# A change to a kernel

A Trainium2 kernel in Tile for eight cores. Each change is traced through the code before it is run; then its result is given, and at the end why.

## The reference

~~~python
import numpy as np
import jax
import jax.numpy as jnp
def _softmax(x, axis=-1):
    return jax.nn.softmax(x, axis=axis)
def _gelu(x):
    return jax.nn.gelu(x, approximate=True)
def _silu(x):
    return jax.nn.silu(x)
def _sigmoid(x):
    return jax.nn.sigmoid(x)
def _layernorm(x, axis=-1, eps=1e-05):
    m = jnp.mean(x, axis=axis, keepdims=True)
    v = jnp.var(x, axis=axis, keepdims=True)
    return (x - m) / jnp.sqrt(v + eps)
def _scatter_add(tgt, idx, src, axis=0):
    return tgt.at[idx].add(src)
def _segment_sum(src, seg, n):
    return jax.ops.segment_sum(src, seg, n)
kernel_name = 'mk_seq_postln_d1_jaxref_r4_a0f94d'
def setup_float32(seed: int=0):
    np.random.seed(seed)
    _w = jnp.asarray
    def _L0_attn_setup():
        import math
        import jax, jax.numpy as jnp
        import numpy as np
        D = 256
        NH = 16
        DH = D // NH
        def _rope(q, k, base=10000.0):
            half = q.shape[-1] // 2
            freqs = jnp.arange(half, dtype=q.dtype) / half
            theta = 1.0 / base ** freqs
            t = jnp.arange(q.shape[-2], dtype=q.dtype)
            ang = t[:, None] * theta[None, :]
            cos = jnp.cos(ang)[None, None, :, :]
            sin = jnp.sin(ang)[None, None, :, :]
            def rot(x):
                x1, x2 = (x[..., :half], x[..., half:])
                return jnp.concatenate([x1 * cos - x2 * sin, x1 * sin + x2 * cos], axis=-1)
            return (rot(q), rot(k))
        key = jax.random.key(0)
        k1, k2, k3 = jax.random.split(key, 3)
        x = jax.random.normal(k1, (2, 512, D), dtype=jnp.float32)
        s = 1.0 / math.sqrt(D)
        W_qkv = jax.random.normal(k2, (D, 3 * D), dtype=jnp.float32) * s
        W_o = jax.random.normal(k3, (D, D), dtype=jnp.float32) * s
        return {'x': x, 'W_qkv': W_qkv, 'W_o': W_o}
    _L0_attn_in = _L0_attn_setup()
    def _L0_ffn_setup():
        import jax, jax.numpy as jnp
        import numpy as np
        IN_DIM = 256
        OUT_DIM = 256
        NUM_EXPERTS = 8
        TOP_K = 2
        key = jax.random.key(0)
        ks = jax.random.split(key, 5)
        s = 1.0 / np.sqrt(IN_DIM)
        x = jax.random.normal(ks[0], (4, 512, IN_DIM), dtype=jnp.float32)
        Wg = jax.random.uniform(ks[1], (IN_DIM, NUM_EXPERTS), jnp.float32, -s, s)
        bg = jnp.zeros((NUM_EXPERTS,), jnp.float32)
        We = jax.random.uniform(ks[2], (NUM_EXPERTS, OUT_DIM, IN_DIM), jnp.float32, -s, s)
        be = jax.random.uniform(ks[3], (NUM_EXPERTS, OUT_DIM), jnp.float32, -s, s)
        return {'x': x, 'Wg': Wg, 'bg': bg, 'We': We, 'be': be}
    _L0_ffn_in = _L0_ffn_setup()
    _d = {'L0_attn_x': _L0_attn_in['x'], 'L0_attn_W_qkv': _L0_attn_in['W_qkv'], 'L0_attn_W_o': _L0_attn_in['W_o'], 'L0_ffn_Wg': _L0_ffn_in['Wg'], 'L0_ffn_bg': _L0_ffn_in['bg'], 'L0_ffn_We': _L0_ffn_in['We'], 'L0_ffn_be': _L0_ffn_in['be']}
    _x0 = _d['L0_attn_x']
    _d['L0_attn_x'] = jax.random.normal(jax.random.fold_in(jax.random.key(0), 1), (16, 1024, 256), dtype=_x0.dtype)
    del _x0
    return _d
def reference_float32(L0_attn_x, L0_attn_W_qkv, L0_attn_W_o, L0_ffn_Wg, L0_ffn_bg, L0_ffn_We, L0_ffn_be):
    def _L0_attn_ref(x, W_qkv, W_o):
        import math
        import jax, jax.numpy as jnp
        import numpy as np
        D = 256
        NH = 16
        DH = D // NH
        def _rope(q, k, base=10000.0):
            half = q.shape[-1] // 2
            freqs = jnp.arange(half, dtype=q.dtype) / half
            theta = 1.0 / base ** freqs
            t = jnp.arange(q.shape[-2], dtype=q.dtype)
            ang = t[:, None] * theta[None, :]
            cos = jnp.cos(ang)[None, None, :, :]
            sin = jnp.sin(ang)[None, None, :, :]
            def rot(x):
                x1, x2 = (x[..., :half], x[..., half:])
                return jnp.concatenate([x1 * cos - x2 * sin, x1 * sin + x2 * cos], axis=-1)
            return (rot(q), rot(k))
        B, T, d = x.shape
        qkv = x @ W_qkv
        q, k, v = jnp.split(qkv, 3, axis=-1)
        q = q.reshape(B, T, NH, DH).transpose(0, 2, 1, 3)
        k = k.reshape(B, T, NH, DH).transpose(0, 2, 1, 3)
        v = v.reshape(B, T, NH, DH).transpose(0, 2, 1, 3)
        q, k = _rope(q, k)
        att = jnp.einsum('bhtd,bhsd->bhts', q, k) / math.sqrt(DH)
        mask = jnp.triu(jnp.full((T, T), -jnp.inf, dtype=att.dtype), 1)
        att = att + mask
        w = jax.nn.softmax(att, axis=-1)
        y = jnp.einsum('bhts,bhsd->bhtd', w, v)
        y = y.transpose(0, 2, 1, 3).reshape(B, T, d)
        return y @ W_o
    def _L0_ffn_ref(x, Wg, bg, We, be):
        import jax, jax.numpy as jnp
        import numpy as np
        IN_DIM = 256
        OUT_DIM = 256
        NUM_EXPERTS = 8
        TOP_K = 2
        gate = jax.nn.softmax(x @ Wg + bg, axis=-1)
        topk_vals, topk_idx = jax.lax.top_k(gate, TOP_K)
        onehot = jax.nn.one_hot(topk_idx, NUM_EXPERTS, dtype=gate.dtype)
        gate_sparse = jnp.einsum('bsk,bske->bse', topk_vals, onehot)
        gate_sparse = gate_sparse / jnp.sum(gate_sparse, axis=-1, keepdims=True)
        y = jnp.einsum('bsi,eoi->bseo', x, We) + be[None, None, :, :].transpose(0, 1, 2, 3)
        out = jnp.einsum('bseo,bse->bso', y, gate_sparse)
        return out
    x = L0_attn_x
    x = _layernorm(x + _L0_attn_ref(x, L0_attn_W_qkv, L0_attn_W_o), axis=-1)
    x = _layernorm(x + _L0_ffn_ref(x, L0_ffn_Wg, L0_ffn_bg, L0_ffn_We, L0_ffn_be), axis=-1)
    return x
_drawn_inputs = setup_float32
def setup_float32(seed=0):
    import zlib
    import numpy as np
    out = dict(_drawn_inputs(seed))
    spreads = {'L0_ffn_bg': (0.0, 0.1)}
    factors = {}
    for name, (base, spread) in spreads.items():
        noise = np.random.default_rng([zlib.crc32(name.encode()), seed]).standard_normal(out[name].shape)
        drawn = base * np.exp(spread * noise) if base else spread * noise
        out[name] = jnp.asarray(drawn.astype(out[name].dtype))
    for name, factor in factors.items():
        out[name] = (out[name] * factor).astype(out[name].dtype)
    return out
def setup_inputs():
    return {k: jnp.asarray(v).astype(jnp.bfloat16) for k, v in setup_float32(0).items()}
def reference(**inputs):
    out = reference_float32(**{k: v.astype(jnp.float32) for k, v in inputs.items()})
    return jax.tree.map(lambda v: v.astype(jnp.bfloat16), out)
~~~

## The kernel

This version passes the check below. Lines that stand in the diff are not repeated here, as marked.

~~~python
import numpy as np
import ml_dtypes
import concourse.bass as bass
import concourse.tile as tile
from concourse import mybir
from concourse.mybir import ActivationFunctionType as AF
from concourse.mybir import AluOpType as ALU
BF = mybir.dt.bfloat16
F32 = mybir.dt.float32
NB, T, D, NH, NE = 2, 1024, 256, 16, 8
NT = T // 128
ET = mybir.EngineType
ORDERED = {ET.PE, ET.DVE, ET.Activation, ET.Pool}
def input_shard_spec():
    return {"L0_attn_x": (("core_a", "core_b", "hbm"), None, None)}
def _const_table():
    p = np.arange(128)
    d = p % 16
    theta = 1.0 / (10000.0 ** ((d // 2) / 8.0))
    ang = np.arange(T)[None, :] * theta[:, None]
    cos = np.cos(ang)
    sin = np.where(d % 2 == 0, -1.0, 1.0)[:, None] * np.sin(ang)
    ident = np.eye(128)
    small = ident
    even = ((p // 16) % 2 == 0).astype(np.float64)
    msk = np.stack([even, 1.0 - even], axis=1)
    return (
        np.concatenate([small, msk], axis=1).astype(ml_dtypes.bfloat16),
        np.concatenate([cos, sin], axis=1).astype(ml_dtypes.bfloat16),
    )
def kernel(tc, ins, outs):
    nc = tc.nc
    x_in, wqkv_in, wo_in = ins["L0_attn_x"], ins["L0_attn_W_qkv"], ins["L0_attn_W_o"]
    wg_in, bg_in, we_in, be_in = ins["L0_ffn_Wg"], ins["L0_ffn_bg"], ins["L0_ffn_We"], ins["L0_ffn_be"]
    out = outs[0]
    small_np, cs_np = _const_table()
    small_d = nc.inline_tensor(small_np, name="small_consts")
    cs_d = nc.inline_tensor(cs_np, name="rope_consts")
    PSUM = bass.MemoryType.PSUM
# ... lines 40 to 46 stand in the diff
    ):
        wq = cp.tile([128, 2, 768], BF, name="wqkv")
        wsw = cp.tile([128, 2, 512], BF, name="wsw")
        wpm = cp.tile([128, 2, 512], BF, name="wpm")
        sm = cp.tile([128, 128 + 2], BF, name="sm")
        cs = cp.tile([128, 2, T], BF, name="cs")
        wox = cp.tile([128, 2, 264], BF, name="wox")
        wo = wox[:, :, 0:256]
        wg = cp.tile([128, 2, NE], BF, name="wg")
        be = cp.tile([NE, D], BF, name="be")
        bgr = cp.tile([1, NE], BF, name="bgr")
        weT = cp.tile([128, 2, NE, D], BF, name="weT")
        xv = [x_in[b].rearrange("(t p) d -> p t d", p=128) for b in range(NB)]
        xs = {}
        for b, c in ((0, 0), (0, 1), (0, 2), (0, 3), (1, 0), (1, 1), (1, 2), (1, 3)):
            if c % 2 == 0:
                xt = pp.tile([128, 2, 2, D], BF, tag="p", name="x")
            xs[b, c] = xt[:, c % 2]
        we_nat = [pp.tile([128, 2, 2, D], BF, tag="p", name="we") for _ in range(4)]
        nc.sync.dma_start(out=xs[0, 0], in_=xv[0][:, 0:2, :])
        nc.scalar.dma_start(out=wq[:], in_=wqkv_in[:, :].rearrange("(k p) o -> p k o", p=128))
        nc.sync.dma_start(out=sm[:], in_=small_d[:, :])
        nc.scalar.dma_start(out=cs[:], in_=cs_d[:, :].rearrange("p (c t) -> p c t", c=2))
        for c in range(1, 4):
            nc.sync.dma_start(out=xs[0, c], in_=xv[0][:, 2 * c : 2 * c + 2, :])
        nc.sync.dma_start(out=wo, in_=wo_in[:, :].rearrange("(k p) o -> p k o", p=128))
        nc.sync.dma_start(out=wg[:], in_=wg_in[:, :].rearrange("(k p) e -> p k e", p=128))
        nc.sync.dma_start(out=be[:], in_=be_in[:, :])
        nc.sync.dma_start(out=bgr[:], in_=bg_in[:].unsqueeze(0))
        wev = we_in[:, :, :].rearrange("e (c p) i -> p e c i", p=128)
        for i in range(4):
            nc.sync.dma_start(out=we_nat[i][:], in_=wev[:, 2 * i : 2 * i + 2, :, :])
        for c in range(4):
            nc.sync.dma_start(out=xs[1, c], in_=xv[1][:, 2 * c : 2 * c + 2, :])
        ident = sm[:, 0:128]
        mskb = sm[:, 128:130]
        msk = cp.tile([128, 2], F32, name="msk")
        neg1 = cp.tile([128, 128], BF, name="neg1")
        warm = cp.tile([128, 1], F32, name="warm")
        mhalf = cp.tile([128, 1], F32, name="mhalf")
# ... lines 87 to 92 stand in the diff
        qT = [cp.tile([128, 2, T], BF, name=f"qT{b}") for b in range(NB)]
        kM = [[cp.tile([128, 2, T], BF, name=f"k{m}{b}") for m in range(2)] for b in range(NB)]
        va = [cp.tile([128, NT, NH, 17], BF, name=f"va{b}") for b in range(NB)]
        for b in range(NB):
            nc.gpsimd.memset(va[b][:, :, :, 16:17], 1.0)
        rden = cp.tile([128, NB * NT, NH], F32, name="rden")
        obuf = cp.tile([128, NB * NT, D], BF, name="obuf")
        every = dp.tile([8, NB * NT, 128, D], BF, name="every")
        wv = wq[:, :, 0:512].rearrange("p k (h s d) -> p k h s d", s=2, d=8)
        pv = wpm[:].rearrange("p k (h d s) -> p k h d s", s=2, d=8)
        sv = wsw[:].rearrange("p k (h d s) -> p k h d s", s=2, d=8)
        for k in range(2):
            for i in range(2):
                nc.vector.tensor_copy(pv[:, k, :, :, i], wv[:, k, :, i, :])
                nc.vector.tensor_copy(sv[:, k, :, :, i], wv[:, k, :, 1 - i, :])
        nc.vector.tensor_copy(msk[:], mskb)
        LAT, DLAT = 220.0, 130.0
        clk = dict(pe=0.0, dve=0.0, pool=0.0, act=0.0)
        bank = [0.0, 0.0]
        INF = float("inf")
        ents = []
        running = []
        nest = [0]
        class Ent:
            def __init__(self, gen, prio, long=False):
                self.gen, self.prio, self.alive = gen, prio, True
                self.nxt = next(gen)
                ents.append(self)
        def resume(e):
            running.append(e)
            try:
                e.nxt = next(e.gen)
            except StopIteration:
                e.alive = False
                ents.remove(e)
            running.remove(e)
        def fill_dve(until):
            if nest[0]:
                return
            nest[0] += 1
            while True:
                best = None
                for e in ents:
                    if e.nxt[0] == "dve" and e not in running:
                        st = max(clk["dve"], e.nxt[1])
                        if best is None or (st, e.prio()) < best[:2]:
                            best = (st, e.prio(), e)
                if best is None or best[0] + best[2].nxt[2] > until + 60:
                    break
                resume(best[2])
            nest[0] -= 1
        def dve(cost, after):
            fill_dve(after)
            clk["dve"] = max(clk["dve"], after) + cost
            return clk["dve"]
# ... lines 148 to 161 stand in the diff
        def qkv(b, c):
            early = b == 0 and c == 0
# ... lines 164 to 170 stand in the diff
                    nc.tensor.transpose(tp[:, k, i * 128 : (i + 1) * 128], xs[b, c][:, i, k * 128 : (k + 1) * 128], ident)
            t = pe(270)
            if early:
                nc.scalar.copy(xT[b][:, :, sl], tp[:])
                t += 700
            else:
                nc.vector.tensor_copy(xT[b][:, :, sl], tp[:])
                t = dve(330, t + LAT)
            free(bk, t)
            tx = t + LAT
            kr = wp.tile([128, 2, 256], BF, tag="kr", name="kr", bufs=2)
            raws = []
            tk = [0.0, 0.0]
            for s in range(2):
                for h in range(2 if double else 1):
                    yield "pe", tx, 270.0, True
                    ps, bk = mtile([128, 2, 256], F32, "ab")
                    for v in range(2):
                        w, g = ((wpm, wsw)[v], h) if double else (wpm, v)
                        col = s * 256 + g * 128
                        if v:
                            yield "pe", 0.0, 270.0, False
                        for k in range(2):
                            nc.tensor.matmul(ps[:, v, :], lhsT=w[:, k, col : col + 128], rhs=xT[b][:, k, sl], start=k == 0, stop=k == 1)
                        t = pe(265)
                    if double:
                        tt = wp.tile([128, 2, 256], BF, tag="rt", name="rt", bufs=3)
                        t = dve(600, t + LAT)
                        nc.vector.tensor_tensor(out=tt[:], in0=ps[:], in1=cs[:, :, sl], op=ALU.mult)
                        free(bk, t)
                        dst = kr[:, h, :] if s else qT[b][:, h, sl]
                        eng.tensor_tensor(out=dst, in0=tt[:, 0, :], in1=tt[:, 1, :], op=ALU.add)
                        tk[s] = dve(200, t + DLAT) if early else pool(623, t + LAT)
                    else:
                        raw = wp.tile([128, 2, 256], BF, tag="raw", name="raw", bufs=4)
                        t = dve(600, t + LAT)
                        nc.vector.tensor_copy(raw[:], ps[:])
                        free(bk, t)
                        swp = wp.tile([128, 2, 256], BF, tag="swp", name="swp", bufs=4)
                        for i in range(2):
                            nc.sync.dma_start(out=swp[i::2], in_=raw[1 - i :: 2])
                        raws.append((raw, swp, t + 3500))
            yield "pe", tx, 270.0, True
            ps, bk = mtile([128, 2, 256], F32, "vp")
            for i in range(2):
                tt = 2 * c + i
                if i:
                    yield "pe", 0.0, 270.0, False
                for k in range(2):
                    nc.tensor.matmul(ps[:, i, :], lhsT=xT[b][:, k, tt * 128 : (tt + 1) * 128], rhs=wq[:, k, 512:768], start=k == 0, stop=k == 1)
                t = pe(265)
            t = dve(600, t + LAT)
            nc.vector.tensor_copy(va[b][:, 2 * c : 2 * c + 2, :, 0:16], ps[:].rearrange("p i (h d) -> p i h d", d=16))
            free(bk, t)
            for s, (raw, swp, ts) in enumerate(raws):
                tt = wp.tile([128, 2, 2, 256], BF, tag="rt2", name="rt2", bufs=2)
                for v, src in ((0, raw), (1, swp)):
                    yield "dve", ts if v else 0.0, 335.0
                    t = dve(335, ts if v else 0.0)
                    nc.vector.tensor_tensor(out=tt[:, v], in0=src[:], in1=cs[:, v : v + 1, sl].to_broadcast([128, 2, 256]), op=ALU.mult)
                eng.tensor_tensor(out=kr[:] if s else qT[b][:, :, sl], in0=tt[:, 0], in1=tt[:, 1], op=ALU.add)
                tk[s] = pool(1105, t + LAT)
            for m in range(2):
                yield "dve", tk[1] + LAT, 265.0
                dve(265, tk[1] + LAT)
                nc.vector.tensor_scalar(out=kM[b][m][:, :, sl], in0=kr[:], scalar1=msk[:, m : m + 1], scalar2=None, op0=ALU.mult)
        def prep():
            for e in range(NE):
                yield "pe", 0.0, 270.0, True
                tp, bk = mtile([128, 2, 256], BF, "wt")
                for oc in range(2):
                    for k in range(2):
                        nc.tensor.transpose(tp[:, k, oc * 128 : (oc + 1) * 128], we_nat[e // 2][:, e % 2, oc, k * 128 : (k + 1) * 128], ident)
                t = dve(331, pe(270) + LAT)
                nc.vector.tensor_copy(weT[:, :, e, :], tp[:])
                free(bk, t)
        def prep_gate():
            woT = wp.tile([128, 2, 256], BF, name="woT", bufs=1)
            yield "pe", 0.0, 270.0, True
            tp, bk = mtile([128, 2, 256], BF, "wt")
            for oc in range(2):
                for k in range(2):
                    nc.tensor.transpose(tp[:, oc, k * 128 : (k + 1) * 128], wo[:, k, oc * 128 : (oc + 1) * 128], ident)
            t = dve(331, pe(270) + LAT)
            nc.vector.tensor_copy(woT[:], tp[:])
            free(bk, t)
            yield "pe", t + LAT, 200.0, True
            ps, bk = mtile([128, 4, NE], F32, "gp")
            for k in range(2):
                for oc in range(2):
                    nc.tensor.matmul(ps[:, k, :], lhsT=woT[:, oc, k * 128 : (k + 1) * 128], rhs=wg[:, oc, :], start=oc == 0, stop=oc == 1)
            for k in range(2):
                nc.tensor.matmul(ps[:, 2, :], lhsT=neg1[:], rhs=wg[:, k, :], start=k == 0, stop=k == 1)
            nc.tensor.matmul(ps[:, 3, :], lhsT=neg1[0:1, :], rhs=bgr[0:1, :], start=True, stop=True)
            t = dve(160, pe(200) + LAT)
            nc.vector.tensor_copy(wox[:, :, 256:264], ps[:, 0:2])
# ... lines 267 to 273 stand in the diff
            yield "pe", tr[0], cost * n, True, True
            pv, bk = mtile([128, NH, 17], F32, "pv")
            longs[0] += 1
            for hi, h in enumerate(order):
                if hi and (hi % n == 0 or hi == 8):
                    yield "pe", tr[hi // 8], cost * n, False
# ... lines 280 to 298 stand in the diff
            yf = ybf[:].rearrange("p h d -> p (h d)")
            tp, bk = mtile([128, 2, 128], BF, "yt")
            for k in range(2):
                nc.tensor.transpose(tp[:, k, :], yf[:, k * 128 : (k + 1) * 128], ident)
            yT = wp.tile([128, 2, 128], BF, name="yT")
            t1 = dve(200, pe(140) + LAT)
            nc.vector.tensor_copy(yT[:], tp[:])
            free(bk, t1)
            yield "pe", t1 + LAT, 460.0, True
            r, bk = mtile([128, 264], F32, "r")
            tsl = slice(t * 128, (t + 1) * 128)
            for k in range(2):
                nc.tensor.matmul(r[:, k * 128 : k * 128 + 128], lhsT=xT[b][:, k, tsl], rhs=ident, start=k == 0, stop=False, skip_group_check=True)
                nc.tensor.matmul(r[:, 256:264], lhsT=xT[b][:, k, tsl], rhs=wg[:, k, :], start=False, stop=False, skip_group_check=True)
            for k in range(2):
                nc.tensor.matmul(r[:], lhsT=yT[:, k, :], rhs=wox[:, k, :], start=False, stop=k == 1, skip_group_check=True)
            rb = wp.tile([128, 264], F32, name="rb")
            t1 = dve(340, pe(460) + LAT)
            nc.vector.tensor_copy(rb[:], r[:])
            free(bk, t1)
            st = wp.tile([128, 6], F32, name="st")
            mv = wp.tile([128, 2], F32, name="mv")
            rs = wp.tile([128, 1], F32, name="rs")
            yield "dve", t1 + DLAT, 335.0
            t1 = dve(335, t1 + DLAT)
            nc.vector.bn_stats(st[:], rb[:, 0:256])
            yield "dve", t1 + DLAT, 80.0
            t1 = dve(80, t1 + DLAT)
            nc.vector.bn_aggr(mv[:], st[:])
            yield "dve", t1 + DLAT, 70.0
            t1 = dve(70, t1 + DLAT)
            rstd(rs, mv)
            tr = pool(505, t1 + LAT)
            lg = wp.tile([128, NE], F32, name="lg")
            yield "dve", t1, 140.0
            dve(140, t1)
            nc.vector.scalar_tensor_tensor(out=lg[:], in0=gs[:, 0, :], scalar=mv[:, 0:1], in1=rb[:, 256:264], op0=ALU.mult, op1=ALU.add)
            yield "dve", tr + LAT, 140.0
            t1 = dve(140, tr + LAT)
            nc.vector.scalar_tensor_tensor(out=lg[:], in0=lg[:], scalar=rs[:], in1=gs[:, 1, :], op0=ALU.mult, op1=ALU.subtract)
            x1 = wp.tile([128, 256], BF, name="x1")
            yield "dve", 0.0, 325.0
            tx = dve(325, 0.0)
            nc.vector.tensor_scalar(out=x1[:], in0=rb[:, 0:256], scalar1=mv[:, 0:1], scalar2=rs[:], op0=ALU.subtract, op1=ALU.mult)
            m8 = wp.tile([128, 8], F32, name="m8")
            yield "dve", t1 + DLAT, 80.0
            t1 = dve(80, t1 + DLAT)
            nc.vector.max(m8[:], lg[:])
            nm = wp.tile([128, 1], F32, name="nm")
            yield "dve", t1 + DLAT, 70.0
            t1 = dve(70, t1 + DLAT)
            nc.vector.tensor_scalar(out=nm[:], in0=m8[:, 0:1], scalar1=-1.0, scalar2=None, op0=ALU.mult)
            ge = wp.tile([128, NE], F32, name="ge")
            yield "act", t1 + LAT, 195.0
            clk["act"] = max(clk["act"], t1 + LAT) + 195
            t1 = clk["act"]
            nc.scalar.activation(ge[:], lg[:], AF.Exp, bias=nm[:], scale=1.0)
            gsum = wp.tile([128, 1], F32, name="gsum")
            gw = wp.tile([128, NE], F32, name="gw")
            yield "dve", t1 + LAT, 140.0
            t1 = dve(140, t1 + LAT)
            nc.vector.scalar_tensor_tensor(out=gw[:], in0=lg[:], scalar=m8[:, 1:2], in1=ge[:], op0=ALU.is_ge, op1=ALU.mult, accum_out=gsum[:])
            yield "dve", t1 + DLAT, 75.0
            t1 = dve(75, t1 + DLAT)
            nc.vector.reciprocal(gsum[:], gsum[:])
            gb = wp.tile([128, NE], BF, name="gb")
# ... lines 365 to 370 stand in the diff
            for k in range(2):
                nc.tensor.transpose(x1p[:, k, :], x1[:, k * 128 : (k + 1) * 128], ident)
            gT = wp.tile([NE, 128], BF, name="gT")
            t1 = pe(210)
            t2 = dve(131, t1 + LAT)
            nc.vector.tensor_copy(gT[:], x1p[0:NE, 2, :])
            x1T = wp.tile([128, 2, 128], BF, name="x1T")
# ... lines 378 to 419 stand in the diff
            yield "dve", t1 + DLAT, 335.0
            t1 = dve(335, t1 + DLAT)
            nc.vector.bn_stats(st2[:], ac[:])
            yield "dve", t1 + DLAT, 75.0
            t1 = dve(75, t1 + DLAT)
            nc.vector.bn_aggr(mv2[:], st2[:])
            yield "dve", t1 + DLAT, 70.0
            t1 = dve(70, t1 + DLAT)
# ... lines 428 to 434 stand in the diff
        def rstd(dst, mv):
            nc.vector.tensor_scalar(out=dst[:], in0=mv[:, 1:2], scalar1=1e-5, scalar2=None, op0=ALU.add)
            nc.gpsimd.tensor_tensor(out=dst[:], in0=dst[:], in1=mhalf[:], op=ALU.pow)
        post_q = []
        inflight = [0]
        def admit():
            while post_q and inflight[0] < 5:
                bt, gen = post_q.pop(0)
                inflight[0] += 1
                Ent(gen, lambda bt=bt: 2 + bt * 0.01)
        groups = [(0, 2), (2, 4), (4, 6), (6, 8), (8, 10), (10, 12), (12, 14), (14, 15), (15, 16)]
        cc_box = []
        prep_ent = []
# ... lines 448 to 467 stand in the diff
        selects = []
        held = [0]
        u_now = [0]
        def emit_select(force=False):
            while selects and (force or max(clk["pool"], selects[0][1]) + 1033 <= clk["pe"] + 1500):
                pt, ready, box, p = selects.pop(0)
                box[p] = max(box[p], pool(1033, ready) + LAT)
                nc.gpsimd.affine_select(out=pt[:], in_=pt[:], pattern=[[0, 8], [1, 128]], compare_op=ALU.is_ge, fill=0.0, base=0, channel_multiplier=-1)
        def start_of(e):
# ... lines 477 to 483 stand in the diff
            best = None
            for e in ents:
                if e.nxt[0] == "pe" and e not in running and start_of(e) <= now + 40:
                    if best is None or e.prio() < best.prio():
                        best = e
            return best
        def fill_pe(earliest, latest):
            while True:
                fill_dve(clk["pe"])
                emit_select()
                e = pick(clk["pe"])
# ... lines 495 to 503 stand in the diff
            while e.alive:
                if e.nxt[0] == "pe":
                    t = start_of(e)
# ... lines 507 to 513 stand in the diff
        def act_stages():
# ... lines 515 to 528 stand in the diff
                    prep_ent.append(Ent(prep(), lambda: 1.2 if u_now[0] > 5 else 4))
                chunk[key] = Ent(qkv(*key), lambda key=key, n=n: (1 if due[key] - u_now[0] <= lead[key] else 5) + n * 0.01)
                n += 1
            slot = [0.0, 0.0, 0.0]
# ... lines 533 to 538 stand in the diff
                    finish(gate)
                if (b, t // 2) in chunk and kb == t and t % 2 == 0:
                    finish(chunk[(b, t // 2)])
                a, c = nslot % 3, (nslot + 1) % 3
                nslot += 2
# ... lines 544 to 550 stand in the diff
                        rows = slice(32 * j, 32 * j + 32)
                        nc.tensor.matmul(
                            st[j // 2][:, j % 2, gi, :],
                            lhsT=kM[b][par][rows, g, kb * 128 : (kb + 1) * 128],
                            rhs=qT[b][rows, g, t * 128 : (t + 1) * 128],
# ... lines 556 to 562 stand in the diff
                    act_stages()
                    pt = pp.tile([128, 2, 4, 128], BF, tag="p", name="p")
                    clk["act"] = max(clk["act"], ts) + 904
                    nc.scalar.activation(pt[:], st[p][:], AF.Exp, scale=0.25)
                    slot[(a, c)[p]] = clk["act"] + LAT
                    box[p] = max(box[p], clk["act"] + LAT)
# ... lines 569 to 579 stand in the diff
                    if e.nxt[1] <= max(clk["pe"], clk["act"]):
                        resume(e)
                fill_pe(clk["pe"] + 60, INF)
            flush_stores()
~~~

## The check

Each version is built for the chip and then run in the instruction-level simulator with its race detector on. The run must end, and the outputs must be finite and agree with the reference within bounds. A version can fail by a data race, a semaphore race, a deadlock, NaN or inf, wrong values, a read of memory that it has not written, or a refusal by the build. The simulator fills memory that was never written with NaN and refuses most reads of bytes that still belong to an earlier tile. Tile gives a tile its slot at its first write; tiles of one tag take their slots in the order in which the code first writes them, while other ready work may be reordered; a deadlock over slots is found when the kernel is built.

## Change 1, to the kernel above

~~~diff
--- before.py
+++ after.py
@@ -40,7 +40,7 @@
     with (
         tc.tile_pool(name="const", bufs=1) as cp,
         tc.tile_pool(name="work", bufs=6) as wp,
-        tc.tile_pool(name="probs", bufs=30) as pp,
+        tc.tile_pool(name="probs", bufs=26) as pp,
         tc.tile_pool(name="dram", bufs=1, space=bass.MemoryType.DRAM) as dp,
         tc.tile_pool(name="ps_s", bufs=3, space=PSUM) as ps_s,
         tc.tile_pool(name="ps_m", bufs=2, space=PSUM) as ps_m,
@@ -87,6 +87,8 @@
         gs = cp.tile([128, 2, NE], F32, name="gs")
         nc.gpsimd.memset(neg1[:], -1.0)
         nc.gpsimd.memset(mhalf[:], -0.5)
+        warm_in = cp.tile([128, 512], BF, name="warm_in")
+        nc.vector.memset(warm_in[:], 0.0)
         nc.vector.memset(warm[:], 0.0)
         nc.scalar.activation(warm[:], warm[:], AF.Exp)
         xT = [cp.tile([128, 2, T], BF, name=f"xT{b}") for b in range(NB)]
@@ -148,14 +150,27 @@
         def pool(cost, after):
             clk["pool"] = max(clk["pool"], after) + cost
             return clk["pool"]
-        def pe(cost):
+        heat = [0.0]
+        def idle_to(t):
+            if t > clk["pe"]:
+                heat[0] += t - clk["pe"]
+                clk["pe"] = t
+        def pe(cost, cols=None):
             clk["pe"] += cost
+            heat[0] = max(heat[0] + cost - (1.9 * cost if cols is None else cols), -900.0)
             return clk["pe"]
         def mtile(shape, dtype, name):
             i = min(range(len(bank)), key=lambda n: bank[n])
             assert bank[i] < INF
             bank[i] = INF
-            return ps_m.tile(shape, dtype, tag="m", name=name), i
+            if i < 2:
+                return ps_m.tile(shape, dtype, tag="m", name=name), i
+            return ps_s.tile(shape, dtype, tag="s", name=name), i
+        def keep_warm(limit):
+            while heat[0] > limit and min(bank) <= clk["pe"]:
+                w, i = mtile([128, 512], F32, "warmup")
+                nc.tensor.matmul(w[:], lhsT=neg1[:], rhs=warm_in[:], start=True, stop=True)
+                bank[i] = pe(265, 512)
         def free(i, t):
             bank[i] = t + LAT
         longs = [0]
@@ -164,7 +179,9 @@
             double = b == 0 and c < 2
             eng = nc.vector if early else nc.gpsimd
             sl = slice(c * 256, (c + 1) * 256)
-            yield "pe", 0.0, 270.0, True
+            seq = [(i // 4, i % 4) for i in range(8)]
+            prior = seq[: max(0, 4 * b + c - 1)]
+            yield "pe", 0.0, 270.0, True, False, lambda: not any(key in chunk and chunk[key].alive for key in prior)
             tp, bk = mtile([128, 2, 256], BF, "tp")
             for i in range(2):
                 for k in range(2):
@@ -267,7 +284,6 @@
             nc.vector.tensor_copy(gs[:], ps[:, 2:4])
             free(bk, t)
         def pv_work(b, t, P, tr):
-            bt = b * NT + t
             n = max(1, 14 // (t + 1))
             order = [0, 1, 2, 3, 8, 9, 10, 11, 4, 5, 6, 7, 12, 13, 14, 15]
             cost = 17.0 * (t + 1)
@@ -280,19 +296,42 @@
                 g, j, par = h // 8, (h % 8) // 2, h % 2
                 for kb in range(t + 1):
                     nc.tensor.matmul(pv[:, h, :], lhsT=P[kb][j // 2][:, j % 2, g * 2 + par, :], rhs=va[b][:, kb, h, :], start=kb == 0, stop=kb == t)
-                pe(cost)
+                pe(cost, cost)
                 if hi % 8 == 7:
                     held[0] -= t + 1
-            tp = clk["pe"]
-            td = dve(165, tp + LAT)
+            pv_end(b, t, pv, bk)
+            longs[0] -= 1
+        def pv_end(b, t, pv, bk):
+            bt = b * NT + t
+            td = dve(165, clk["pe"] + LAT)
             nc.vector.reciprocal(rden[:, bt, :], pv[:, :, 16])
             ybf = wp.tile([128, NH, 16], BF, name="ybf", bufs=8)
             td = dve(335, td + DLAT)
             nc.vector.tensor_tensor(out=ybf[:], in0=pv[:, :, 0:16], in1=rden[:, bt, :].unsqueeze(2).to_broadcast([128, NH, 16]), op=ALU.mult)
             free(bk, td)
-            longs[0] -= 1
             post_q.append((bt, post_work(b, t, ybf, td + LAT)))
             admit()
+        last = {}
+        def pv_last(b, t, P, kbs, tr):
+            first, final = "pv" not in last, len(kbs) == 1
+            for n, kb in enumerate(kbs):
+                yield "pe", tr[kb], 275.0, first and n == 0
+                if first and n == 0:
+                    last["pv"], last["bk"] = mtile([128, NH, 17], F32, "pv")
+                for h in range(NH):
+                    g, j, par = h // 8, (h % 8) // 2, h % 2
+                    nc.tensor.matmul(
+                        last["pv"][:, h, :],
+                        lhsT=P[kb][j // 2][:, j % 2, g * 2 + par, :],
+                        rhs=va[b][:, kb, h, :],
+                        start=first and n == 0 and h == 0,
+                        stop=final,
+                        skip_group_check=True,
+                    )
+                pe(275, 275)
+            held[0] -= 2 * len(kbs)
+            if final:
+                pv_end(b, t, last["pv"], last["bk"])
         def post_work(b, t, ybf, tr):
             bt = b * NT + t
             yield "pe", tr, 140.0, True
@@ -365,6 +404,10 @@
             yield "dve", t1 + DLAT, 133.0
             t1 = dve(133, t1 + DLAT)
             nc.vector.tensor_scalar(out=gb[:], in0=gw[:], scalar1=gsum[:], scalar2=None, op0=ALU.mult)
+            if bt == NB * NT - 1:
+                gf = wp.tile([128, NE], F32, name="gf", bufs=1)
+                dve(133, t1)
+                nc.vector.tensor_scalar(out=gf[:], in0=gw[:], scalar1=gsum[:], scalar2=None, op0=ALU.mult)
             yield "pe", max(t1, tx) + LAT, 210.0, True
             x1p, bk = mtile([128, 3, 128], BF, "x1p")
             nc.tensor.transpose(x1p[0:NE, 2, :], gb[:], ident)
@@ -378,42 +421,64 @@
             t1 = dve(200, t1 + LAT)
             nc.vector.tensor_copy(x1T[:], x1p[:, 0:2, :])
             free(bk, t1)
-            gd = dp.tile([NE, 128], BF, name=f"gd{bt}", tag=f"gd{bt}")
-            nc.sync.dma_start(out=gd[:], in_=gT[:])
-            G = wp.tile([128, NE, 128], BF, name="G")
-            nc.sync.dma_start(out=G[:], in_=gd[:].unsqueeze(0).to_broadcast([128, NE, 128]))
-            tg = t2 + 5500
-            xg = wp.tile([128, NE, 2, 128], BF, name="xg", bufs=4)
-            tsc = []
-            for i in range(4):
-                yield "dve", tg, 335.0
-                tsc.append(dve(335, tg))
-                nc.vector.tensor_tensor(
-                    out=xg[:, 2 * i : 2 * i + 2],
-                    in0=x1T[:].unsqueeze(1).to_broadcast([128, 2, 2, 128]),
-                    in1=G[:, 2 * i : 2 * i + 2, :].unsqueeze(2).to_broadcast([128, 2, 2, 128]),
-                    op=ALU.mult,
-                )
-            while prep_ent[0].alive:
-                yield "pe", INF if prep_ent[0].alive else 0.0, 1.0, True, True
-            yield "pe", tsc[0] + LAT, 530.0, True, True
-            yp, bk = mtile([128, 256], F32, "yp")
-            longs[0] += 1
-            nc.tensor.matmul(yp[:], lhsT=gT[:], rhs=be[:], start=True, stop=False, skip_group_check=True)
-            for k in range(2):
-                nc.tensor.matmul(yp[:, k * 128 : (k + 1) * 128], lhsT=x1T[:, k, :], rhs=ident, start=False, stop=False, skip_group_check=True)
-            pe(265)
-            for e in range(NE):
-                if e:
-                    yield "pe", tsc[e // 2] + LAT, 265.0, False
+            ac = wp.tile([128, 256], F32, name="ac")
+            if bt < NB * NT - 1:
+                gd = dp.tile([NE, 128], BF, name=f"gd{bt}", tag=f"gd{bt}")
+                nc.sync.dma_start(out=gd[:], in_=gT[:])
+                G = wp.tile([128, NE, 128], BF, name="G")
+                nc.sync.dma_start(out=G[:], in_=gd[:].unsqueeze(0).to_broadcast([128, NE, 128]))
+                tg = t2 + 5500
+                xg = wp.tile([128, NE, 2, 128], BF, name="xg", bufs=4)
+                tsc = []
+                for i in range(4):
+                    yield "dve", tg, 335.0
+                    tsc.append(dve(335, tg))
+                    nc.vector.tensor_tensor(
+                        out=xg[:, 2 * i : 2 * i + 2],
+                        in0=x1T[:].unsqueeze(1).to_broadcast([128, 2, 2, 128]),
+                        in1=G[:, 2 * i : 2 * i + 2, :].unsqueeze(2).to_broadcast([128, 2, 2, 128]),
+                        op=ALU.mult,
+                    )
+                yield "pe", tsc[0] + LAT, 530.0, True, True, lambda: not prep_ent[0].alive
+                yp, bk = mtile([128, 256], F32, "yp")
+                longs[0] += 1
+                nc.tensor.matmul(yp[:], lhsT=gT[:], rhs=be[:], start=True, stop=False, skip_group_check=True)
                 for k in range(2):
-                    nc.tensor.matmul(yp[:], lhsT=xg[:, e, k, :], rhs=weT[:, k, e, :], start=False, stop=e == NE - 1 and k == 1, skip_group_check=True)
-                t1 = pe(265)
-            ac = wp.tile([128, 256], F32, name="ac")
-            t1 = dve(331, t1 + LAT)
-            nc.vector.tensor_copy(ac[:], yp[:])
-            free(bk, t1)
-            longs[0] -= 1
+                    nc.tensor.matmul(yp[:, k * 128 : (k + 1) * 128], lhsT=x1T[:, k, :], rhs=ident, start=False, stop=False, skip_group_check=True)
+                pe(265)
+                for e in range(NE):
+                    if e:
+                        yield "pe", tsc[e // 2] + LAT, 265.0, False
+                    for k in range(2):
+                        nc.tensor.matmul(yp[:], lhsT=xg[:, e, k, :], rhs=weT[:, k, e, :], start=False, stop=e == NE - 1 and k == 1, skip_group_check=True)
+                    t1 = pe(265)
+                t1 = dve(331, t1 + LAT)
+                nc.vector.tensor_copy(ac[:], yp[:])
+                free(bk, t1)
+                longs[0] -= 1
+            else:
+                yield "pe", t1 + LAT, 270.0, True
+                yp, bk = mtile([128, 256], F32, "yp")
+                nc.tensor.matmul(yp[:], lhsT=gT[:], rhs=be[:], start=True, stop=False, skip_group_check=True)
+                for k in range(2):
+                    nc.tensor.matmul(yp[:, k * 128 : (k + 1) * 128], lhsT=x1T[:, k, :], rhs=ident, start=False, stop=k == 1, skip_group_check=True)
+                t1 = pe(265) + LAT
+                nc.scalar.copy(ac[:], yp[:])
+                t1 += 300
+                clk["act"] = max(clk["act"], t1)
+                free(bk, t1)
+                t1 += LAT
+                for e2 in range(NE // 2):
+                    yield "pe", 0.0, 530.0, True
+                    yp, bk = mtile([128, 2, 256], F32, "yp")
+                    for k in range(2):
+                        nc.tensor.matmul(yp[:], lhsT=x1T[:, k, :], rhs=weT[:, k, 2 * e2 : 2 * e2 + 2, :], start=k == 0, stop=k == 1)
+                    tp = pe(530) + LAT
+                    for i in range(2):
+                        e = 2 * e2 + i
+                        t1 = dve(335, max(t1, tp)) + DLAT
+                        nc.vector.scalar_tensor_tensor(out=ac[:], in0=yp[:, i, :], scalar=gf[:, e : e + 1], in1=ac[:], op0=ALU.mult, op1=ALU.add)
+                    free(bk, t1)
             st2 = wp.tile([128, 6], F32, name="st2")
             mv2 = wp.tile([128, 2], F32, name="mv2")
             rs2 = wp.tile([128, 1], F32, name="rs2")
@@ -428,7 +493,7 @@
             rstd(rs2, mv2)
             pool(505, t1 + LAT)
             t1 = pool(1189, 0.0)
-            nc.gpsimd.tensor_scalar(out=obuf[:, bt, :], in0=ac[:], scalar1=mv2[:, 0:1], scalar2=rs2[:], op0=ALU.subtract, op1=ALU.mult)
+            (nc.gpsimd if bt < NB * NT - 3 else nc.vector).tensor_scalar(out=obuf[:, bt, :], in0=ac[:], scalar1=mv2[:, 0:1], scalar2=rs2[:], op0=ALU.subtract, op1=ALU.mult)
             done_tile(bt)
             inflight[0] -= 1
             admit()
@@ -448,20 +513,31 @@
         stores = []
         left = {i: hi - lo for i, (lo, hi) in enumerate(groups)}
         ov = out[:, :, :].rearrange("(r b) (t p) d -> r (b t) p d", b=NB, p=128)
+        lastbuf = cp.tile([128, 8, 2, D], BF, name="lastbuf")
+        lv = out[:, :, :].rearrange("(r b) (t p) d -> p r (b t) d", b=NB, p=128)
         def flush_stores():
             while stores:
                 lo, hi = stores.pop(0)
                 for t in range(lo, hi):
                     for h in range(2):
-                        nc.sync.dma_start(out=ov[4 * h : 4 * h + 4, t], in_=every[4 * h : 4 * h + 4, t])
+                        rs = slice(4 * h, 4 * h + 4)
+                        if t >= 14:
+                            nc.sync.dma_start(out=lv[:, rs, t, :], in_=lastbuf[:, rs, t - 14, :])
+                        else:
+                            nc.sync.dma_start(out=ov[rs, t], in_=every[rs, t])
         def done_tile(bt):
             for i, (lo, hi) in enumerate(groups):
                 if lo <= bt < hi:
                     left[i] -= 1
                     if left[i] == 0:
                         cc = cc_box[0]
-                        inc = cc.remote_dma_broadcast_einops(every[:, lo:hi], obuf[:, lo:hi, :], remote_sem=cc.sems[i], repeat="R p t f -> S R t p f", exact_deps=True)
-                        cc.wait_inc(cc.sems[i], inc, acquire=[every[:, lo:hi]])
+                        if lo >= 14:
+                            dst = lastbuf[:, :, lo - 14 : hi - 14, :]
+                            inc = cc.remote_dma_broadcast_einops(dst, obuf[:, lo:hi, :], remote_sem=cc.sems[i], repeat="R p t f -> S p R t f")
+                        else:
+                            dst = every[:, lo:hi]
+                            inc = cc.remote_dma_broadcast_einops(dst, obuf[:, lo:hi, :], remote_sem=cc.sems[i], repeat="R p t f -> S R t p f", exact_deps=True)
+                        cc.wait_inc(cc.sems[i], inc, acquire=[dst])
                         flush_stores()
                         stores.append((lo, hi))
         units = [(b, t, kb) for b in range(NB) for t in range(NT) for kb in [t] + list(range(t))]
@@ -477,7 +553,9 @@
             t = max(clk["pe"], e.nxt[1])
             if e.nxt[3]:
                 t = max(t, min(bank))
-                if len(e.nxt) > 4 and longs[0]:
+                if len(e.nxt) > 4 and e.nxt[4] and longs[0]:
+                    t = INF
+                if len(e.nxt) > 5 and not e.nxt[5]():
                     t = INF
             return t
         def pick(now):
@@ -495,9 +573,10 @@
                 if e is None:
                     if clk["pe"] >= earliest:
                         return
-                    clk["pe"] = min(clk["pe"] + 60, max(earliest, clk["pe"] + 1))
+                    idle_to(min(clk["pe"] + 60, max(earliest, clk["pe"] + 1)))
+                    keep_warm(300)
                     continue
-                if clk["pe"] + e.nxt[2] > latest + 150 and clk["pe"] >= earliest and held[0] < 24:
+                if clk["pe"] + e.nxt[2] > latest + 150 and clk["pe"] >= earliest and held[0] < 20:
                     return
                 resume(e)
         def finish(e):
@@ -507,7 +586,7 @@
                     if t == INF:
                         fill_pe(clk["pe"] + 100, clk["pe"] + 600)
                         continue
-                    clk["pe"] = max(clk["pe"], t)
+                    idle_to(t)
                 fill_dve(clk["pe"])
                 if e.alive:
                     resume(e)
@@ -515,14 +594,14 @@
             for e in list(ents):
                 if e.nxt[0] == "act" and e.nxt[1] <= clk["act"] + 20:
                     resume(e)
-        with tc.collective(replica_groups=[list(range(8))], shared_outs=[every[:]], sems=len(groups)) as cc, tc.manual_schedule(engines=ORDERED):
+        with tc.collective(replica_groups=[list(range(8))], shared_outs=[every[:], lastbuf[:]], sems=len(groups)) as cc, tc.manual_schedule(engines=ORDERED):
             cc_box.append(cc)
+            chunk = {}
             first = Ent(qkv(0, 0), lambda: 0)
             finish(first)
             gate = Ent(prep_gate(), lambda: 0.5)
             due = {(0, 1): 3, (0, 2): 10, (0, 3): 21, (1, 0): 36, (1, 1): 39, (1, 2): 46, (1, 3): 57}
             lead = {(0, 1): 99, (0, 2): 8, (0, 3): 9, (1, 0): 14, (1, 1): 10, (1, 2): 8, (1, 3): 8}
-            chunk = {}
             n = 0
             for key in due:
                 if key == (0, 3):
@@ -533,6 +612,7 @@
             nslot = 0
             Ps = {}
             Pr = {}
+            Kt = {}
             for u, (b, t, kb) in enumerate(units):
                 u_now[0] = u
                 if u == 2:
@@ -544,7 +624,8 @@
                 earliest = max(slot[a], slot[c])
                 fill_pe(earliest, clk["act"] - 480 - LAT)
                 st = [ps_s.tile([128, 2, 4, 128], F32, tag="s", name="s") for _ in range(2)]
-                clk["pe"] = max(clk["pe"], earliest)
+                idle_to(earliest)
+                keep_warm(600)
                 for gi in range(4):
                     g, par = gi // 2, gi % 2
                     for j in range(4):
@@ -556,7 +637,7 @@
                             start=True,
                             stop=True,
                         )
-                ts = pe(480) + LAT
+                ts = pe(480, 512) + LAT
                 box = Pr.setdefault((b, t), [0.0, 0.0])
                 P = []
                 for p in range(2):
@@ -569,11 +650,19 @@
                     if kb == t:
                         selects.append((pt, clk["act"] + LAT, box, p))
                     P.append(pt)
+                    Kt.setdefault((b, t), {})[kb] = clk["act"] + LAT
                 held[0] += 2
                 Ps.setdefault((b, t), {})[kb] = P
-                if (kb == t - 1) or t == 0:
+                if b == NB - 1 and t == NT - 1:
+                    if kb >= t - 2 and kb < t:
+                        emit_select(force=True)
+                        kbs = [t] + list(range(t - 1)) if kb == t - 2 else [t - 1]
+                        Kt[b, t][t] = max(box)
+                        Ent(pv_last(b, t, Ps[b, t], kbs, Kt[b, t]), lambda kb=kb: 1 + kb * 0.01)
+                elif (kb == t - 1) or t == 0:
                     emit_select(force=True)
                     Ent(pv_work(b, t, Ps.pop((b, t)), box), lambda u=u: 1.5 + u * 0.001)
+            bank.extend(slot)
             while ents:
                 act = [e for e in ents if e.nxt[0] == "act"]
                 for e in act:
~~~

### Trace

1. Hunks in order.
 - `probs` goes from 30 to 26 slots, tag "p".
 - New `warm_in` [128,512] BF, with a vector memset.
 - `heat`, `idle_to` and `keep_warm` add matmuls into an "m" tile; `mtile` may take tag "s" for i >= 2.
 - `qkv` gets a gate lambda in its yield.
 - `pv_work` is split into `pv_work` and `pv_end`; the new `pv_last` shares a dict `last`.
 - `post_work` gets `gf`, and for bt = 15 a path without `gd`, `G` and `xg`.
 - The final scale moves to `nc.vector` for bt >= 13.
 - `lastbuf` [128,8,2,256] in SBUF replaces `every` for groups 14 and 15.
 - `start_of` reads nxt[4] and nxt[5]; the `held` limit goes from 24 to 20.
 - `lastbuf` joins `shared_outs`; `chunk` is created earlier; `Kt` is added; the last row creates `pv_last` entries; `bank.extend(slot)`.

2. Can 26 slots lock? Forced filling begins at `held[0] >= 20`, so about 22 probability tiles may be held. The two batch-1 x tiles (`xs[1,*]`, two chunks each) make 24. The four `we` tiles leave when `prep` runs, at priority 1.2 after unit 5, when few probability tiles are held. The threshold drops by the same four as the slots. No cycle is visible.

3. `warm_in` and `neg1` are both memset before any warm matmul. Output [128,512] F32 is 2048 bytes, one bank. Nobody reads the tile, and its slot is released after its matmul. A `start=True` there clears only its own bank, which no live tile shares. Each warm matmul changes heat by 265 - 512 = -247, so the loop ends.

4. The qkv gate: for (1,0), `prior = seq[:3]`; for (0,1) it is empty. `chunk` is defined before `Ent(qkv(0, 0))`. An INF from the gate leads `finish` into `fill_pe`, which runs the earlier chunks. This closes.

5. The remote path. Groups (14,15) and (15,16) write `lastbuf[:, :, 0:1]` and `[:, :, 1:2]`; each has its own `cc.sems[i]`, and `wait_inc(... acquire=[dst])` comes before the store reading `lastbuf[:, rs, t - 14, :]`. No local writer or earlier reader of `lastbuf` exists, so a peer arriving early overwrites nothing live. In `lv`, b has stride 8 times that of t, so (b t) merges. `rs` in `flush_stores` is local.

6. The bt = 15 path. `yp` [128,2,256] F32 is one bank, with 512 moving columns. `scalar_tensor_tensor` reads one PSUM tensor, one SBUF tensor and an F32 [128,1] pointer: one PSUM input, as the Trainium skill's PSUM page requires. `gf` is written before x1p. `weT` is ready because `prep` ran long before. `ac` is seeded with be and x1, then receives 8 experts. The sum is correct.

7. `bank.extend(slot)` runs after the last scores. Tag "s" slots are two banks each and a 2 KiB tile fits. No PE work holding a tile depends on a later allocation. This closes.

8. `pv_last` flags. The tile is 16*17*4 = 1088 bytes in one bank. `start` only at h = 0 of the first trip clears the bits of the whole bank in all four quadrants; the other heads overwrite where bits are clear, then accumulate. By the PSUM page of the Trainium skill this idiom is sound for disjoint columns, provided one tile serves all key blocks.

9. Does one tile serve them? The last row is b = 1, t = 7, with kb order 7,0,1,...,6. At kb = 5 an entry is created with kbs = [7,0,1,2,3,4,5]; at kb = 6 one with kbs = [6]. `first, final = "pv" not in last, len(kbs) == 1` stands before the first yield, and `Ent.__init__` does `self.nxt = next(gen)`. So `first` is fixed at creation, while `last["pv"]` is set only when the first entry is resumed past its first yield. Is the first entry resumed before the second is created?

10. The only chance is `fill_pe` in unit kb = 6. Call A0 the modelled end of kb = 5's first exp. The second ends at A0 + 904. `Kt[b, t][t] = max(box)`, and box took `clk["act"] + LAT`, so the first entry is ready no sooner than A0 + 1124.

11. In unit kb = 6, slots rotate by two among three, so c is the slot of kb = 5's p = 0: `earliest` = A0 + 220 (the other slot is older). `latest` = A0 + 904 - 700 = A0 + 204. `pick` accepts the entry only when PE time reaches A0 + 1084. With nothing ready, PE time advances to A0 + 220 and returns, perhaps after one or two 265 warm matmuls. Work started before A0 + 220 adds at most about 530, to A0 + 750. Work beyond `latest + 150` returns. PE starts that fill at the end of kb = 5's scores, at most A0 - 1124, whether PE or ACT is the limit. So the entry is not reached.

12. Could `held[0] >= 20` push PE further? The last row contributes 7 units * 2 = 14. pv_work(1,6) adds 14, or 7 after its first half, but 14 + 6 = 20 is met after three units of the last row, and that work has priority 1.51 to 1.57 against posts at 2 or more. Its total is 16*17*7 = 1904, below two units' filling. By kb = 6 it has ended and held is 14. The push does not apply. `act_stages` resumes only "act" entries and `fill_dve` only "dve" ones.

13. So the second entry is built with `first` True. The first, priority 1.05, takes a tile and accumulates seven key blocks in it; its `final` is False, so it never calls `pv_end`. The second, ready about one unit later, calls `mtile` again, replaces `last["pv"]`, issues `start` and adds only kb = 6. If it cut in earlier, later blocks of the first would go to the new tile, also without the earlier ones. `pv_end` then divides by the denominator of this partial tile.

14. Consequence: the last 128 queries of each core's second batch attend to keys 768..895 only, in place of 0..1023. The denominator stays positive, so values are finite, but the attention term is noisier by roughly 0.1 to 0.2, and top-2 routing may flip for some rows. The abandoned tile's `bank` entry stays INF, but four others remain, so no assert or hang.

15. Forecast: the memory, flags and semaphores examined hold; the certain fault in the printed scheduling is the duplicated `first`, giving finite wrong rows in one sixteenth of the output. The doubt is whether the bounds notice it, and whether an unseen line moves the PE clock.

Verdict before the run: it gives wrong values (chance of passing: 21 in 100).

### Result

The version gave wrong values.

~~~text
AssertionError: relative error 4.711363e-02 > 2e-2
assert 0.0471136260303388 < 0.02
~~~

## Trying a fix

Step 13 found it: both `pv_last` entries carry `first` True, so the last row keeps only `kb` = 6, and 4.711363e-02 exceeds 2e-2. A repair can fix the roles by `kbs` and hold the second entry until the first is through.

~~~diff
--- before.py
+++ after.py
@@ -314,7 +314,8 @@
         last = {}
         def pv_last(b, t, P, kbs, tr):
-            first, final = "pv" not in last, len(kbs) == 1
+            final = len(kbs) == 1
+            first = not final
             for n, kb in enumerate(kbs):
-                yield "pe", tr[kb], 275.0, first and n == 0
+                yield "pe", tr[kb], 275.0, n == 0, False, lambda: first or "done" in last
                 if first and n == 0:
                     last["pv"], last["bk"] = mtile([128, NH, 17], F32, "pv")
@@ -330,4 +331,5 @@
                     )
                 pe(275, 275)
+            last["done"] = True
             held[0] -= 2 * len(kbs)
             if final:
~~~

The first entry alone takes a tile and issues `start`; the second adds `kb` = 6 to that tile and ends the row. The gate sits at `n == 0`, where `start_of` tests it. It also asks for a free bank it does not use, a small risk of delay, but holders go on without new banks. The tile now lives longer, so a slot deadlock or a second hidden fault remains possible. Chance of passing: 88 in 100.

The patched version passed the check.

The run confirms that giving the two entries fixed roles and one tile brings the last row within the bounds; the patched version was not run on a chip. The patch cures the fault. Its gate is asked, since `n == 0` makes `nxt[3]` True for the second entry too. It gives up a little freedom: that entry waits for a free bank that it does not use. No run tested the gate apart from the new `first`.

## Why change 1 failed

The rule comes from the code: `Ent.__init__` runs `self.nxt = next(gen)`, so everything before a generator's first yield executes when its entry is created, and a test there sees shared state as it is then. Before the change, one `pv_work` generator handled all key blocks of a row and kept its tile in the local `pv`, so no such test existed. A chip would be harmed too (not run): the built program itself computes the wrong sum.

The trace in hindsight. Step 9 decided it, by setting the creation-time test of `last` against its later write; steps 10 to 12 argued that the first entry had not been resumed by then. Recounted, these stand: readiness at A0 + 1124, pick at A0 + 1084, `earliest` A0 + 220, `latest` A0 + 204, held 14, cost 1904, 1088 bytes. Step 11's "perhaps after one or two 265 warm matmuls" and step 12's "By kb = 6 it has ended" rested on an estimate of the modelled schedule, and step 14's "0.1 to 0.2" on a guess of size. The result settles one doubt of step 15: the bounds do notice. The patched version passed with only these two entries altered, which bears out the place. No second fault showed.

To carry over. When generators share state and each is advanced to its first yield as its entry is created, check which lines run then, and whether a test there reads state that another generator writes only after being resumed.
